# A change to a kernel

A Trainium2 kernel in Tile for eight cores. Each change is traced through the code before it is run; then its result is given, and at the end why.

## The inputs

From the reference program:

~~~python
kernel_name = 'mk_flamingo_gated_d1_seqx_r4_15c073'
~~~

The reference program's inputs, by name, type and shape, before any split over the cores:

~~~text
x: bfloat16 [4, 1024, 256]
ctx_1024: bfloat16 [4, 77, 256]
fside_1xSxS2_0: bfloat16 [1, 1024, 77]
g_xattn: bfloat16 [1]
g_ffn: bfloat16 [1]
L0_xattn_W1: bfloat16 [256, 256]
L0_xattn_b1: bfloat16 [256]
L0_xattn_W2: bfloat16 [256, 256]
L0_xattn_b2: bfloat16 [256]
L0_ffn_router_w: bfloat16 [256, 8]
L0_ffn_router_b: bfloat16 [8]
L0_ffn_w1: bfloat16 [8, 256, 2048]
L0_ffn_w2: bfloat16 [8, 1024, 256]
~~~

## The kernel

This version passes the check below.

~~~python
import concourse.bass as bass
from concourse import mybir, dve_ops
from concourse.libnrt import PhysicalAddress, get_dma_mask_from_physical, logical_to_physical_core_id
BF = mybir.dt.bfloat16
F32 = mybir.dt.float32
F16 = mybir.dt.float16
I16 = mybir.dt.int16
ALU = mybir.AluOpType
ACTF = mybir.ActivationFunctionType
AX = mybir.AxisListType
ENG = mybir.EngineType
BIG = 3.3895313892515355e38
GROUPS = [list(range(8))]
def input_shard_spec():
    return {
        "x": (("core_a", "core_b"), "hbm", None),
        "ctx_1024": (("core_a", "core_b"), None, None),
        "fside_1xSxS2_0": (None, "hbm", None),
    }
def kernel(tc, ins, outs):
    nc = tc.nc
    V, S, G, T = nc.vector, nc.scalar, nc.gpsimd, nc.tensor
    w1_d, w2_d = ins["L0_ffn_w1"], ins["L0_ffn_w2"]
    with tc.sbuf_pool(name="sb", bufs=1) as sb:
        def mk(name, shape, dt=F32, **k):
            return sb.tile(shape, dt, name=name, **k)
        fin = mk("fin", [128, 4, 256], BF)
        every = mk("every", [128, 8, 4, 256], BF)
        x2 = mk("x2", [128, 4, 256])
        x2n = mk("x2n", [128, 4, 256], BF)
        coef2 = mk("coef2", [128, 4])
        P = mk("P", [128, 4, 512], BF)
        PT = mk("PT", [128, 4, 4, 128], BF)
        yc = mk("yc", [128, 3 * 576], BF)
        idb = mk("idb", [128, 128], BF)
        ones = mk("ones", [128, 128], BF)
        gt = mk("gt", [128, 2])
        with tc.manual_schedule(engines={ENG.PE, ENG.DVE, ENG.Activation, ENG.Pool, ENG.SP}):
            body(tc, nc, V, S, G, T, ins, mk, sb, w1_d, w2_d, fin, x2, x2n, coef2, P, PT, yc, idb, ones, gt)
        ov = outs[0].rearrange("b (h p c) d -> p (b h) c d", h=2, c=4)
        with tc.collective(replica_groups=GROUPS, shared_outs=[every[:]], sems=4) as cc:
            for arm in tc.SwitchCoreId([ENG.Pool, ENG.SP, ENG.Activation], n=128):
                r = arm.logical % 8
                base = arm.logical - r
                phys = [logical_to_physical_core_id(base + q) for q in range(8)]
                if r != 0:
                    pa = PhysicalAddress.from_phys(phys[0], node_id=arm.pa.node_id)
                    mask = get_dma_mask_from_physical(phys[r], phys[0])
                    for c in range(4):
                        cc.remote_dma(every[:, r, c, :], fin[:, c, :], remote_sem=cc.sems[c], pid=pa.pnc, routing_id=pa.rid, dma_engine_mask=mask)
                else:
                    cc.wait_entry_barrier(synchronizes=[every[:]])
                    inc = sum(bin(get_dma_mask_from_physical(phys[q], phys[0])).count("1") for q in range(1, 8))
                    nc.scalar.dma_start(out=ov[:, 0], in_=fin[:])
                    for c in range(4):
                        cc.wait_inc(cc.sems[c], inc, acquire=[every[:, 1:8, c, :]])
                        eng = nc.sync if c % 2 == 0 else nc.scalar
                        eng.dma_start(out=ov[:, 1:8, c, :], in_=every[:, 1:8, c, :])
def body(tc, nc, V, S, G, T, ins, mk, sb, w1_d, w2_d, fin, x2, x2n, coef2, P, PT, yc, idb, ones, gt):
    x_d, ctx_d, mask_d = ins["x"], ins["ctx_1024"], ins["fside_1xSxS2_0"]
    cxx = mk("cxx", [77, 264], BF)
    W1 = mk("W1", [128, 2, 256], BF)
    W2 = mk("W2", [128, 2, 256], BF)
    x = mk("x", [128, 4, 256], BF)
    mask = mk("mask", [128, 4, 77], BF)
    brow = mk("brow", [1, 512], BF)
    Rw = mk("Rw", [128, 2, 8], BF)
    rowc = mk("rowc", [1, 10], BF)
    ctx = cxx[:, 0:256]
    S.preload_act_table_set("natural_log_exp_and_others")
    nc.sync.dma_start(out=ctx, in_=ctx_d[0])
    nc.scalar.dma_start(out=W1[:], in_=ins["L0_xattn_W1"].rearrange("(k p) d -> p k d", p=128))
    nc.sync.dma_start(out=W2[:], in_=ins["L0_xattn_W2"].rearrange("(k p) d -> p k d", p=128))
    nc.scalar.dma_start(out=x[:], in_=x_d[0].rearrange("(p c) d -> p c d", c=4))
    nc.sync.dma_start(out=brow[:, 0:256], in_=ins["L0_xattn_b1"].rearrange("(o e) -> o e", o=1))
    nc.sync.dma_start(out=brow[:, 256:512], in_=ins["L0_xattn_b2"].rearrange("(o e) -> o e", o=1))
    nc.scalar.dma_start(out=mask[:], in_=mask_d[0].rearrange("(p c) d -> p c d", c=4))
    nc.scalar.dma_start(out=Rw[:], in_=ins["L0_ffn_router_w"].rearrange("(k p) e -> p k e", p=128))
    consts = {e: {v: e.to_reg(v) for v in vs} for e, vs in ((T, (1,)), (S, (1, 2, 256)), (V, (1, 2, 256, 512, 576)))}
    zz = mk("zz", [128, 256], BF)
    xsb = mk("xsb", [128, 3 * 576], BF)
    tri = mk("tri", [128, 128], BF)
    iot = mk("iot", [128, 512], F16)
    epsc = mk("epsc", [128, 1])
    segm = mk("segm", [128, 4, 8])
    ec = mk("ec", [128, 33], BF)
    V.memset(zz[:], 0.0)
    V.memset(ones[:], 1.0)
    V.memset(epsc[:], 1e-5)
    V.memset(segm[:], 1.0)
    V.memset(segm[:, :, 0:1], 0.0)
    V.memset(ec[:, 0:1], 0.0)
    G.memset(yc[:], 0.0)
    V.memset(xsb[:, 512:576], 0.0)
    V.memset(xsb[:, 1088:1728], 0.0)
    G.affine_select(out=idb[:], in_=ones[:], pattern=[[-1, 128]], compare_op=ALU.is_equal, fill=0.0, base=0, channel_multiplier=1)
    G.dma_start(out=rowc[:, 0:8], in_=ins["L0_ffn_router_b"].rearrange("(o e) -> o e", o=1))
    G.dma_start(out=rowc[:, 8:9], in_=ins["g_xattn"].rearrange("(o e) -> o e", o=1))
    G.dma_start(out=rowc[:, 9:10], in_=ins["g_ffn"].rearrange("(o e) -> o e", o=1))
    G.affine_select(out=tri[:], in_=ones[:], pattern=[[1, 128]], compare_op=ALU.is_gt, fill=0.0, base=0, channel_multiplier=-1)
    G.iota(iot[:], pattern=[[1, 512]], base=0, channel_multiplier=0, allow_small_or_imprecise_dtypes=True)
    w1 = [mk(f"w1_{e}", [128, 2, 2048], BF) for e in range(8)]
    w2 = [mk(f"w2_{e}", [128, 8, 256], BF) for e in range(8)]
    for e in range(8):
        nc.sync.dma_start(out=w1[e][:], in_=w1_d[e].rearrange("(k p) h -> p k h", p=128))
        nc.sync.dma_start(out=w2[e][:], in_=w2_d[e].rearrange("(f p) d -> p f d", p=128))
    with tc.psum_pool(name="psA", bufs=1) as pA:
        def pt(name):
            return pA.tile([128, 4, 128], BF, name=name, tag="t", bufs=2)
        def ptf(name):
            return pA.tile([128, 512], F32, name=name, tag="t", bufs=2)
        def pm(name):
            return pA.tile([128, 512], F32, name=name, tag="m", bufs=2)
        def mm(out, l, r, start=False, stop=True):
            T.matmul(out, l, r, start=start, stop=stop, skip_group_check=True)
        t_c = pt("t_c")
        m_h = pm("m_h")
        av = [pA.tile([128, 512], F32, name=f"av{c}") for c in range(4)]
        ex, cb, sm, tb = av[0][:, 272:274], av[0][:, 280:357], av[1][:, 272:320], av[2]
        def warm(n, dst=None):
            dst = av[3][:, 0:256] if dst is None else dst
            for _ in range(n):
                mm(dst, zz[:, 0:128], zz[:], start=True)
        warm(10)
        ctxT = mk("ctxT", [128, 2, 77], BF)
        W1T = mk("W1T", [128, 2, 256], BF)
        W2T = mk("W2T", [128, 2, 256], BF)
        for k in range(2):
            T.transpose(t_c[:, k, 0:77], cxx[:, k * 128:(k + 1) * 128], idb[0:77, 0:77])
        S.copy(ctxT[:], t_c[:, 0:2, 0:77])
        for W, WT, eng in ((W1, W1T, V.tensor_copy), (W2, W2T, S.copy)):
            t = pt("t_w")
            for k in range(2):
                for o in range(2):
                    T.transpose(t[:, k * 2 + o, :], W[:, o, k * 128:(k + 1) * 128], idb[:])
            eng(WT[:].rearrange("p k d -> p (k d)"), t[:].rearrange("p a b -> p (a b)"))
        warm(2)
        def split(name, m, scale=None):
            hi, lo = mk(name + "h", [128, 2, 77], BF), mk(name + "l", [128, 2, 77], BF)
            src = m[:, 0:154].rearrange("p (k n) -> p k n", k=2)
            if scale is None:
                S.copy(hi[:], src)
                V.tensor_tensor(lo[:], src, hi[:], ALU.subtract)
            else:
                S.activation(hi[:], src, ACTF.Copy, scale=scale)
                V.scalar_tensor_tensor(lo[:], src, scale, hi[:], ALU.mult, ALU.subtract)
            return hi, lo
        def part(m, w, r, start=False, stop=False):
            for o in range(2):
                for k in range(2):
                    mm(m[:, o * 77:(o + 1) * 77], w[:, k, o * 128:(o + 1) * 128], r[:, k, :], start=start and o == 0 and k == 0, stop=stop and k == 1)
        def bias(m, lo):
            for o in range(2):
                mm(m[:, o * 77:(o + 1) * 77], brow[0:1, lo + o * 128:lo + (o + 1) * 128], ones[0:1, 0:77], stop=False)
        part(m_h, W1T, ctxT, start=True)
        bias(m_h, 0)
        for o in range(2):
            for k in range(2):
                mm(ex[:, o:o + 1], W1T[:, k, o * 128:(o + 1) * 128], ones[:, 0:1], start=(k == 0 and o == 0), stop=(k == 1))
        st = mk("st", [128, 4, 6])
        mv = mk("mv", [128, 4, 2])
        V.bn_stats(st[:, 0, :], x[:, 0, :])
        hh, hl = split("h", m_h)
        nm1 = mk("nm1", [128, 2])
        W1h = mk("W1h", [128, 2, 256], BF)
        W1l = mk("W1l", [128, 2, 256], BF)
        S.activation(nm1[:], ex, ACTF.Copy, scale=-1.0 / 256)
        for o in range(2):
            S.activation(W1h[:, o, :], W1[:, o, :], ACTF.Identity, bias=nm1[:, o:o + 1])
        def w1lo(o):
            V.scalar_tensor_tensor(W1l[:, o, :], W1[:, o, :], nm1[:, o:o + 1], W1h[:, o, :], ALU.add, ALU.subtract)
        xT = mk("xT", [128, 2, 4, 128], BF)
        bb = mk("bb", [128, 4, 128], BF)
        for j in range(4):
            mm(tb[:, j * 128:(j + 1) * 128], brow[0:1, j * 128:(j + 1) * 128], ones[0:1, :], start=True)
        tx = []
        for k in range(2):
            t = pt("t_x")
            for c in range(4):
                T.transpose(t[:, c, :], x[:, c, k * 128:(k + 1) * 128], idb[:])
            tx.append(t)
            if k == 0:
                m_kp = pm("m_kp")
                part(m_kp, W2T, hh, start=True)
                bias(m_kp, 256)
                part(m_kp, W2T, hl, stop=True)
        for c in range(1, 4):
            V.bn_stats(st[:, c, :], x[:, c, :])
        warm(2)
        kph, kpl = split("kp", m_kp, 1.0 / 16)
        S.copy(xT[:, 0], tx[0][:])
        w1lo(0)
        m_u = pm("m_u")
        part(m_u, W2, kph, start=True)
        part(m_u, W2, kpl, stop=True)
        mm(sm[:, 0:10], ones[0:1, :], rowc[:], start=True)
        for k in range(2):
            mm(sm[:, 16:24], ones[:], Rw[:, k, :], stop=(k == 1))
        warm(2)
        w1lo(1)
        uh, ul = split("u", m_u)
        for c in range(4):
            V.bn_aggr(mv[:, c, :], st[:, c, :])
        V.tensor_copy(xT[:, 1], tx[1][:])
        S.copy(bb[:].rearrange("p a b -> p (a b)"), tb[:])
        m_M = pm("m_M")
        part(m_M, W1h, uh, start=True)
        part(m_M, W1h, ul)
        part(m_M, W1l, uh, stop=True)
        terms = [(bb[:, 2 + o, :], t_[:, o, :]) for t_ in (kph, kpl) for o in range(2)]
        terms += [(bb[:, o, :], t_[:, o, :]) for t_ in (uh, ul) for o in range(2)]
        for i, (l, r) in enumerate(terms):
            mm(cb, l, r, start=(i == 0), stop=(i == 7))
        lnv = mk("lnv", [128, 4])
        nrs = mk("nrs", [128, 4])
        std = mk("std", [128, 4, 1])
        mh, ml = split("M", m_M)
        S.activation(lnv[:], mv[:, :, 1], ACTF.Ln, bias=epsc[:])
        S.activation(std[:, :, 0], lnv[:], ACTF.Exp, scale=0.5)
        S.activation(nrs[:], lnv[:], ACTF.Exp, scale=-0.5)
        smb = mk("smb", [128, 32])
        S.copy(smb[:, 0:10], sm[:, 0:10])
        S.copy(smb[:, 16:24], sm[:, 16:24])
        mcb = mk("mcb", [128, 4, 77])
        mc = mk("mc", [128, 4, 77])
        V.tensor_tensor(mcb[:], mask[:], cb.rearrange("p (o n) -> p o n", o=1).to_broadcast([128, 4, 77]), ALU.add)
        G.tensor_scalar(nrs[:], nrs[:], -1.0, None, ALU.mult)
        sps = pm("m_s")
        spv = sps[:, 0:308].rearrange("p (c n) -> p c n", c=4)
        for c in range(4):
            for k in range(2):
                mm(spv[:, c, :], xT[:, k, c, :], mh[:, k, :], start=(k == 0 and c == 0), stop=False)
        for c in range(4):
            for k in range(2):
                mm(spv[:, c, :], xT[:, k, c, :], ml[:, k, :], stop=(k == 1))
        Rp = mk("Rp", [128, 2, 8])
        Rh = mk("Rh", [128, 2, 8], BF)
        Rl = mk("Rl", [128, 2, 8], BF)
        crl = mk("crl", [77, 8], BF)
        gq = mk("gq", [128, 2])
        sc = mk("sc", [128, 4, 77])
        nmx = mk("nmx", [128, 4])
        pe = mk("pe", [128, 4, 77])
        ssum = mk("ssum", [128, 4])
        rbs = smb[:, 0:8].rearrange("p (o e) -> p o e", o=1)
        G.tensor_scalar(gq[:], smb[:, 8:10], 40.0, -40.0, ALU.min, ALU.max)
        G.tensor_scalar(smb[:, 16:24], smb[:, 16:24], -1.0 / 256, None, ALU.mult)
        for k in range(2):
            G.tensor_tensor(Rp[:, k, :], smb[:, 16:24], Rw[:, k, :], ALU.add)
        G.tensor_copy(Rh[:], Rp[:])
        G.tensor_tensor(Rl[:], Rp[:], Rh[:], ALU.subtract)
        S.activation(gq[:], gq[:], ACTF.Exp, scale=-2.0)
        for c in range(4):
            V.tensor_scalar(mc[:, c, :], mcb[:, c, :], std[:, c, :], None, ALU.mult)
            V.custom_op(dve_ops.TENSOR_TENSOR_REDUCE_ADD_MIN, out=sc[:, c, :], in0=spv[:, c, :], in1=mc[:, c, :],
                        s0=BIG, s1=nrs[:, c:c + 1], accum_out=nmx[:, c:c + 1])
        warm(5)
        cr = ptf("cr")
        for k in range(2):
            mm(cr[0:77, 0:8], ctxT[:, k, :], Rh[:, k, :], start=(k == 0), stop=False)
            mm(cr[0:77, 0:8], ctxT[:, k, :], Rl[:, k, :], stop=(k == 1))
        for c in range(4):
            S.activation(pe[:, c, :], sc[:, c, :], ACTF.Exp, scale=-1.0, bias=nmx[:, c:c + 1], accum_out=ssum[:, c:c + 1])
            if c == 0:
                S.copy(cxx[:, 256:264], cr[0:77, 0:8])
        V.tensor_tensor(crl[:], cr[0:77, 0:8], cxx[:, 256:264], ALU.subtract)
        for c in range(4):
            mm(av[c][:, 0:256], idb[:], x[:, c, :], start=True, stop=False)
        zt = pm("m_z")
        zv = zt[:, 0:32].rearrange("p (c e) -> p c e", c=4)
        for c in range(4):
            for k in range(2):
                mm(zv[:, c, :], xT[:, k, c, :], Rh[:, k, :], start=(k == 0 and c == 0), stop=False)
                mm(zv[:, c, :], xT[:, k, c, :], Rl[:, k, :], stop=False)
        dmz = pm("dmz")
        rcs = mk("rcs", [128, 4, 1])
        rg = mk("rg", [128, 4, 1])
        V.tensor_scalar(gt[:], gq[:], 1.0, None, ALU.add)
        V.tensor_scalar(gq[:], gq[:], -1.0, 1.0, ALU.mult, ALU.add)
        V.reciprocal(gt[:], gt[:])
        V.tensor_tensor(gt[:], gt[:], gq[:], ALU.mult)
        warm(4, dmz[:, 0:256])
        V.reciprocal(rcs[:, :, 0], ssum[:])
        ph = mk("ph", [128, 4, 77], BF)
        pl = mk("pl", [128, 4, 77], BF)
        phT = mk("phT", [77, 4, 128], BF)
        plT = mk("plT", [77, 4, 128], BF)
        th, tl = pt("t_h"), pt("t_l")
        for q in range(2):
            cs = slice(2 * q, 2 * q + 2)
            V.scalar_tensor_tensor(ph[:, cs, :], pe[:, cs, :], gt[:, 0:1], rcs[:, cs, :].to_broadcast([128, 2, 77]), ALU.mult, ALU.mult)
            if q == 0:
                V.tensor_scalar(rg[:, :, 0], rcs[:, :, 0], gt[:, 0:1], None, ALU.mult)
        for c in range(4):
            V.scalar_tensor_tensor(pl[:, c, :], pe[:, c, :], rg[:, c, :], ph[:, c, :], ALU.mult, ALU.subtract)
        for q in range(2):
            cs = slice(2 * q, 2 * q + 2)
            for c in range(2 * q, 2 * q + 2):
                T.transpose(th[0:77, c, :], ph[:, c, :], idb[:])
            S.copy(phT[:, cs, :], th[0:77, cs, :])
            for c in range(2 * q, 2 * q + 2):
                T.transpose(tl[0:77, c, :], pl[:, c, :], idb[:])
            if q == 0:
                S.copy(plT[:, cs, :], tl[0:77, cs, :])
            else:
                V.tensor_copy(plT[:, cs, :], tl[0:77, cs, :])
        st2 = mk("st2", [128, 4, 6])
        mv2 = mk("mv2", [128, 4, 2])
        for c in range(4):
            mm(av[c][:, 0:256], phT[:, c, :], cxx[:, 0:256], stop=False)
            mm(av[c][:, 0:256], plT[:, c, :], cxx[:, 0:256])
            mm(zv[:, c, :], phT[:, c, :], cxx[:, 256:264], stop=False)
            mm(zv[:, c, :], plT[:, c, :], cxx[:, 256:264], stop=False)
            mm(zv[:, c, :], phT[:, c, :], crl[:])
            V.bn_stats(st2[:, c, :], av[c][:, 0:256])
        for c in range(4):
            V.bn_aggr(mv2[:, c, :], st2[:, c, :])
        rs2 = mk("rs2", [128, 4, 1])
        nmr = mk("nmr", [128, 4])
        S.activation(rs2[:, :, 0], mv2[:, :, 1], ACTF.Ln, bias=epsc[:])
        S.activation(rs2[:, :, 0], rs2[:, :, 0], ACTF.Exp, scale=-0.5)
        dmy = ptf("dmy")
        warm(14, dmy[:, 0:256])
        lg = mk("lg", [128, 4, 8])
        lm = mk("lm", [128, 4, 1])
        eq = mk("eq", [128, 4, 8])
        cu = mk("cu", [128, 4, 8])
        oh = mk("oh", [128, 8, 4], BF)
        ge = mk("ge", [128, 4, 8])
        gs = mk("gs", [128, 4])
        V.tensor_tensor(lg[:], zv, rs2[:].to_broadcast([128, 4, 8]), ALU.mult)
        V.scalar_tensor_tensor(nmr[:], mv2[:, :, 0], -1.0, rs2[:, :, 0], ALU.mult, ALU.mult)
        V.tensor_tensor(lg[:], lg[:], rbs.to_broadcast([128, 4, 8]), ALU.add)
        V.tensor_reduce(out=lm[:, :, 0], in_=lg[:], axis=AX.X, op=ALU.max)
        for c in range(4):
            S.activation(x2n[:, c, :], av[c][:, 0:256], ACTF.Identity, bias=nmr[:, c:c + 1], scale=rs2[:, c, :])
        V.tensor_tensor(eq[:], lg[:], lm[:].to_broadcast([128, 4, 8]), ALU.is_equal)
        V.tensor_tensor_scan(cu[:].rearrange("p c e -> p (c e)"), segm[:].rearrange("p c e -> p (c e)"), eq[:].rearrange("p c e -> p (c e)"), 0.0, ALU.mult, ALU.add)
        V.scalar_tensor_tensor(oh[:].rearrange("p e c -> p c e"), cu[:], 1.0, eq[:], ALU.is_equal, ALU.mult)
        ohf = oh[:].rearrange("p e c -> p (e c)")
        V.tensor_tensor_scan(ec[:, 1:33], ones[:, 0:32], ohf, 0.0, ALU.mult, ALU.add)
        V.tensor_tensor(ge[:], lg[:], lm[:].to_broadcast([128, 4, 8]), ALU.subtract)
        cnt = ptf("cnt")
        mm(cnt[:, 0:32], tri[:], ohf, start=True, stop=False)
        mm(cnt[:, 0:32], ones[:], ec[:, 0:32])
        mm(cnt[:, 64:97], ones[:], ec[:])
        warm(3, dmy[:, 0:256])
        bss = mk("bss", [1, 36])
        nn = mk("nn", [1, 8])
        big = mk("big", [1, 1], mybir.dt.int32)
        b4 = bss[:].rearrange("p (e c) -> p e c", c=4)
        slo = mk("slo", [128, 8, 4])
        slot = mk("slot", [128, 4])
        V.tensor_tensor(slo[:], cnt[:, 0:32].rearrange("p (e c) -> p e c", e=8), oh[:], ALU.mult)
        V.tensor_reduce(out=slot[:], in_=slo[:].rearrange("p e c -> p c e"), axis=AX.X, op=ALU.add)
        S.copy(bss[:, 0:33], cnt[0:1, 64:97])
        G.tensor_tensor(nn[:], b4[:, 1:9, 0], b4[:, 0:8, 0], ALU.subtract)
        for c in range(4):
            V.tensor_scalar(P[:, c, :], iot[:], slot[:, c:c + 1], None, ALU.is_equal)
            if c == 2:
                V.tensor_reduce(out=big[:], in_=nn[:], axis=AX.X, op=ALU.max)
        S.activation(ge[:], ge[:], ACTF.Exp)
        S.preload_act_table_set("silu_and_others")
        io = mk("io", [1, 32], I16)
        go = mk("go", [1, 8])
        ov = mk("ov", [1, 8])
        G.tensor_scalar(io[:, 8:16], nn[:], 1.0, 256.0, ALU.max, ALU.min)
        G.tensor_copy(io[:, 0:8], b4[:, 0:8, 0])
        G.tensor_scalar(io[:, 16:24], nn[:], -256.0, 1.0, ALU.add, ALU.max)
        G.tensor_scalar(ov[:], nn[:], 256.0, None, ALU.is_gt)
        G.tensor_scalar(go[:], b4[:, 0:8, 0], -256.0, None, ALU.add)
        G.tensor_tensor(go[:], go[:], ov[:], ALU.mult)
        G.tensor_scalar(io[:, 24:32], go[:], 512.0, None, ALU.add)
        for k in range(2):
            xs = pm(f"xs{k}")
            for c in range(4):
                mm(xs[:], x2n[:, c, k * 128:(k + 1) * 128], P[:, c, :], start=(c == 0), stop=(c == 3))
            S.copy(xsb[:, k * 576:k * 576 + 512], xs[:])
            for c in range(k, k + 1 + 2 * k):
                S.copy(x2[:, c, :], av[c][:, 0:256])
        warm(10, dmy[:, 0:256])
    def regs(eng, nm, lo):
        r = [eng.alloc_register(f"{nm}{i}") for i in range(8)]
        eng.load(r, io[0:1, lo:lo + 8])
        return r
    def shp(eng, nr, base, stride=None):
        cv = consts[eng]
        sr = [eng.shape_register(base + i) for i in range(8)]
        for i in range(0, 8, 4):
            eng.move_shape(sr[i:i + 4], [[(cv[1], nr[j])] + ([(cv[stride], cv[2])] if stride else []) for j in range(i, i + 4)])
        return sr
    why = "prefix sums of 512 one-hot tokens lie in range"
    xr = [mk(f"xr{e}", [128, 2, 576], BF) for e in range(8)]
    nbig = nc.values_load(big[0:1, 0:1], engines=[ENG.PE, ENG.DVE, ENG.Activation], min_val=0, max_val=512, skip_runtime_bounds_check_because=why)
    semx = [tc.alloc_semaphore(f"semx{e}") for e in range(8)]
    semy = tc.alloc_semaphore("semy")
    CAP = 256
    def experts(tg, nlo, olo, mid):
        nT = regs(T, "nT" + tg, nlo)
        shT = shp(T, nT, 0)
        nV = regs(V, "nV" + tg, nlo)
        oV = regs(V, "oV" + tg, olo)
        shF = shp(V, nV, 8, 576)
        oV = [nc.s_assert_within(V.snap(r), 0, 512, skip_runtime_bounds_check_because=why) for r in oV]
        nS = regs(S, "nS" + tg, nlo)
        shS = shp(S, nS, 0, CAP)
        def fetch(e):
            with tc.tile_critical(done={(semx[e], 1): [xsb, xr[e]]}):
                V.custom_op(
                    dve_ops.TENSOR_SCALAR_MUL_SAT,
                    out=xr[e][:, :, 0:CAP].shape_from_register(shF[e]),
                    in0=xsb[:, bass.ds(oV[e], 1152)].rearrange("p (k n) -> p k n", k=2)[:, :, 0:CAP].shape_from_register(shF[e]),
                    s0=1.0, s1=1.0, imm2=BIG,
                ).then_inc(semx[e], 1)
        fetch(0)
        shV = shp(V, nV, 0)
        shY = shp(V, nV, 16, CAP)
        with tc.psum_pool(name="psC" + tg, bufs=1, reuse_waits="tile") as pC:
            units = [(e, f) for e in range(8) for f in range(4)]
            hs, yt = {}, {}
            def first(u):
                e, fu = units[u]
                sh = shT[e]
                a = pC.tile([128, 2, CAP], F32, name="a" + tg, tag="ag", bufs=6)
                g = pC.tile([128, 2, CAP], F32, name="g" + tg, tag="ag", bufs=6)
                for dst, base in ((a, 0), (g, 1024)):
                    for j in range(2):
                        col = base + (fu * 2 + j) * 128
                        for k in range(2):
                            T.matmul(dst[:, j, :].shape_from_register(sh), w1[e][:, k, col:col + 128], xr[e][:, k, 0:CAP].shape_from_register(sh), start=(k == 0), stop=(k == 1))
                sl = sb.tile([128, 2, CAP], BF, name="sl" + tg, tag="sl", bufs=3)
                h = sb.tile([128, 2, CAP], BF, name="h" + tg, tag="h", bufs=3)
                S.activation(sl[:].shape_from_register(shS[e]), a[:].shape_from_register(shS[e]), ACTF.Silu)
                for j in range(2):
                    V.custom_op(dve_ops.TENSOR_MUL_SAT, out=h[:, j, :].shape_from_register(shV[e]), in0=g[:, j, :].shape_from_register(shV[e]),
                                in1=sl[:, j, :].shape_from_register(shV[e]), s0=BIG, s1=-BIG)
                hs[u] = h
            def second(u):
                e, fu = units[u]
                sh = shT[e]
                if fu == 0:
                    yt[e] = pC.tile([128, 2, CAP], F32, name="y" + tg, tag="y", bufs=2)
                y = yt[e]
                for j in range(2):
                    for dk in range(2):
                        f = fu * 2 + j
                        T.matmul(y[:, dk, :].shape_from_register(sh), w2[e][:, f, dk * 128:(dk + 1) * 128], hs[u][:, j, :].shape_from_register(sh),
                                 start=(f == 0 and dk == 0), stop=(f == 7), skip_group_check=True)
                if fu == 3:
                    with tc.tile_critical(done={(semy, 1): [y, yc]}):
                        V.custom_op(
                            dve_ops.TENSOR_SCALAR_MUL_SAT,
                            out=yc[:, bass.ds(oV[e], 1152)].rearrange("p (k n) -> p k n", k=2)[:, :, 0:CAP].shape_from_register(shF[e]),
                            in0=y[:].shape_from_register(shY[e]),
                            s0=1.0, s1=1.0, imm2=BIG,
                        ).then_inc(semy, 1)
            LA = 2
            for u in range(34):
                if u < 32:
                    first(u)
                    if units[u][1] == 0 and units[u][0] < 7:
                        fetch(units[u][0] + 1)
                if u >= LA:
                    second(u - LA)
                mid(u, pC)
    def build_PT(u, pC):
        if u in (10, 14, 18, 22):
            b = (u - 10) // 4
            t = pC.tile([128, 4, 128], BF, name="ptp", tag="ag", bufs=6)
            for c in range(4):
                T.transpose(t[:, c, :], P[:, c, b * 128:(b + 1) * 128], idb[:])
            V.tensor_copy(PT[:, b], t[:])
        if u == 4:
            V.tensor_reduce(out=gs[:], in_=ge[:], axis=AX.X, op=ALU.add)
            V.reciprocal(coef2[:], gs[:])
            V.tensor_scalar(coef2[:], coef2[:], gt[:, 1:2], None, ALU.mult)
    def unsort(tg):
        with tc.psum_pool(name="psD" + tg, bufs=1, reuse_waits="tile") as pD:
            ys = mk("ys" + tg, [128, 4, 256], BF)
            yT = [pD.tile([128, 2, 256], BF, name=f"yT{tg}{q}") for q in range(2)]
            for b in range(4):
                for dk in range(2):
                    T.transpose(yT[b // 2][:, b % 2, dk * 128:(dk + 1) * 128], yc[:, dk * 576 + b * 128:dk * 576 + (b + 1) * 128], idb[:])
            S.copy(ys[:, 0:2, :], yT[0][:])
            V.tensor_copy(ys[:, 2:4, :], yT[1][:])
            for c in range(4):
                o = pD.tile([128, 256], F32, name="o" + tg, tag="o", bufs=4)
                for b in range(4):
                    T.matmul(o[:], PT[:, b, c, :], ys[:, b, :], start=(b == 0), stop=(b == 3))
                V.scalar_tensor_tensor(fin[:, c, :], o[:], coef2[:, c:c + 1], x2[:, c, :], ALU.mult, ALU.add)
    experts("A", 8, 0, build_PT)
    unsort("A")
    with tc.If(nbig > CAP):
        experts("B", 16, 24, lambda u, p: None)
        unsort("B")
~~~

## The check

Each version is built for the chip and then run in the instruction-level simulator with its race detector on. The run must end, and the outputs must be finite and agree with the reference within bounds. A version can fail by a data race, a semaphore race, a deadlock, NaN or inf, wrong values, a read of memory that it has not written, or a refusal by the build. The simulator fills memory that was never written with NaN and refuses most reads of bytes that still belong to an earlier tile. Tile gives a tile its slot at its first write; tiles of one tag take their slots in the order in which the code first writes them, while other ready work may be reordered; a deadlock over slots is found when the kernel is built. The race detector takes semaphore waits and drains, with what follows from them, as order. Queue order serves between TensorE's matmuls and transposes, except in the row-tile case below; on another engine it does not order a compute instruction's write after an earlier compute instruction's read, whatever the distance. It also counts as data races, when nothing orders them, two engines on one PSUM bank and 32-partition quadrant, reads included; two matmuls from different row tiles of one tiling mode into one bank and quadrant; and two Pool instructions in which different Q7 cores both read or both write the same 16 partitions, the cores being counted from each operand's start partition. A wait on an engine's compute instruction covers its earlier compute instructions. Most reads of SBUF or PSUM bytes last written under another tensor's name are refused, padding included.

## Change 1, to the kernel above

~~~diff
--- before.py
+++ after.py
@@ -39,7 +39,7 @@
             body(tc, nc, V, S, G, T, ins, mk, sb, w1_d, w2_d, fin, x2, x2n, coef2, P, PT, yc, idb, ones, gt)
         ov = outs[0].rearrange("b (h p c) d -> p (b h) c d", h=2, c=4)
         with tc.collective(replica_groups=GROUPS, shared_outs=[every[:]], sems=4) as cc:
-            for arm in tc.SwitchCoreId([ENG.Pool, ENG.SP, ENG.Activation], n=128):
+            for arm in tc.SwitchCoreId([ENG.Pool, ENG.SP], n=128):
                 r = arm.logical % 8
                 base = arm.logical - r
                 phys = [logical_to_physical_core_id(base + q) for q in range(8)]
@@ -51,11 +51,10 @@
                 else:
                     cc.wait_entry_barrier(synchronizes=[every[:]])
                     inc = sum(bin(get_dma_mask_from_physical(phys[q], phys[0])).count("1") for q in range(1, 8))
-                    nc.scalar.dma_start(out=ov[:, 0], in_=fin[:])
+                    nc.sync.dma_start(out=ov[:, 0], in_=fin[:])
                     for c in range(4):
                         cc.wait_inc(cc.sems[c], inc, acquire=[every[:, 1:8, c, :]])
-                        eng = nc.sync if c % 2 == 0 else nc.scalar
-                        eng.dma_start(out=ov[:, 1:8, c, :], in_=every[:, 1:8, c, :])
+                        nc.sync.dma_start(out=ov[:, 1:8, c, :], in_=every[:, 1:8, c, :])
 def body(tc, nc, V, S, G, T, ins, mk, sb, w1_d, w2_d, fin, x2, x2n, coef2, P, PT, yc, idb, ones, gt):
     x_d, ctx_d, mask_d = ins["x"], ins["ctx_1024"], ins["fside_1xSxS2_0"]
     cxx = mk("cxx", [77, 264], BF)
@@ -76,7 +75,7 @@
     nc.sync.dma_start(out=brow[:, 256:512], in_=ins["L0_xattn_b2"].rearrange("(o e) -> o e", o=1))
     nc.scalar.dma_start(out=mask[:], in_=mask_d[0].rearrange("(p c) d -> p c d", c=4))
     nc.scalar.dma_start(out=Rw[:], in_=ins["L0_ffn_router_w"].rearrange("(k p) e -> p k e", p=128))
-    consts = {e: {v: e.to_reg(v) for v in vs} for e, vs in ((T, (1,)), (S, (1, 2, 256)), (V, (1, 2, 256, 512, 576)))}
+    consts = {e: {v: e.to_reg(v) for v in vs} for e, vs in ((T, (1,)), (S, (1, 2, 512, 576)), (V, (1, 2, 576)))}
     zz = mk("zz", [128, 256], BF)
     xsb = mk("xsb", [128, 3 * 576], BF)
     tri = mk("tri", [128, 128], BF)
@@ -347,7 +346,6 @@
         warm(3, dmy[:, 0:256])
         bss = mk("bss", [1, 36])
         nn = mk("nn", [1, 8])
-        big = mk("big", [1, 1], mybir.dt.int32)
         b4 = bss[:].rearrange("p (e c) -> p e c", c=4)
         slo = mk("slo", [128, 8, 4])
         slot = mk("slot", [128, 4])
@@ -357,20 +355,11 @@
         G.tensor_tensor(nn[:], b4[:, 1:9, 0], b4[:, 0:8, 0], ALU.subtract)
         for c in range(4):
             V.tensor_scalar(P[:, c, :], iot[:], slot[:, c:c + 1], None, ALU.is_equal)
-            if c == 2:
-                V.tensor_reduce(out=big[:], in_=nn[:], axis=AX.X, op=ALU.max)
         S.activation(ge[:], ge[:], ACTF.Exp)
         S.preload_act_table_set("silu_and_others")
-        io = mk("io", [1, 32], I16)
-        go = mk("go", [1, 8])
-        ov = mk("ov", [1, 8])
-        G.tensor_scalar(io[:, 8:16], nn[:], 1.0, 256.0, ALU.max, ALU.min)
+        io = mk("io", [1, 16], I16)
+        G.tensor_scalar(io[:, 8:16], nn[:], 1.0, None, ALU.max)
         G.tensor_copy(io[:, 0:8], b4[:, 0:8, 0])
-        G.tensor_scalar(io[:, 16:24], nn[:], -256.0, 1.0, ALU.add, ALU.max)
-        G.tensor_scalar(ov[:], nn[:], 256.0, None, ALU.is_gt)
-        G.tensor_scalar(go[:], b4[:, 0:8, 0], -256.0, None, ALU.add)
-        G.tensor_tensor(go[:], go[:], ov[:], ALU.mult)
-        G.tensor_scalar(io[:, 24:32], go[:], 512.0, None, ALU.add)
         for k in range(2):
             xs = pm(f"xs{k}")
             for c in range(4):
@@ -391,89 +380,89 @@
         return sr
     why = "prefix sums of 512 one-hot tokens lie in range"
     xr = [mk(f"xr{e}", [128, 2, 576], BF) for e in range(8)]
-    nbig = nc.values_load(big[0:1, 0:1], engines=[ENG.PE, ENG.DVE, ENG.Activation], min_val=0, max_val=512, skip_runtime_bounds_check_because=why)
     semx = [tc.alloc_semaphore(f"semx{e}") for e in range(8)]
     semy = tc.alloc_semaphore("semy")
-    CAP = 256
-    def experts(tg, nlo, olo, mid):
-        nT = regs(T, "nT" + tg, nlo)
-        shT = shp(T, nT, 0)
-        nV = regs(V, "nV" + tg, nlo)
-        oV = regs(V, "oV" + tg, olo)
-        shF = shp(V, nV, 8, 576)
-        oV = [nc.s_assert_within(V.snap(r), 0, 512, skip_runtime_bounds_check_because=why) for r in oV]
-        nS = regs(S, "nS" + tg, nlo)
-        shS = shp(S, nS, 0, CAP)
-        def fetch(e):
-            with tc.tile_critical(done={(semx[e], 1): [xsb, xr[e]]}):
-                V.custom_op(
-                    dve_ops.TENSOR_SCALAR_MUL_SAT,
-                    out=xr[e][:, :, 0:CAP].shape_from_register(shF[e]),
-                    in0=xsb[:, bass.ds(oV[e], 1152)].rearrange("p (k n) -> p k n", k=2)[:, :, 0:CAP].shape_from_register(shF[e]),
-                    s0=1.0, s1=1.0, imm2=BIG,
-                ).then_inc(semx[e], 1)
-        fetch(0)
-        shV = shp(V, nV, 0)
-        shY = shp(V, nV, 16, CAP)
-        with tc.psum_pool(name="psC" + tg, bufs=1, reuse_waits="tile") as pC:
-            units = [(e, f) for e in range(8) for f in range(4)]
-            hs, yt = {}, {}
-            def first(u):
-                e, fu = units[u]
-                sh = shT[e]
-                a = pC.tile([128, 2, CAP], F32, name="a" + tg, tag="ag", bufs=6)
-                g = pC.tile([128, 2, CAP], F32, name="g" + tg, tag="ag", bufs=6)
-                for dst, base in ((a, 0), (g, 1024)):
-                    for j in range(2):
-                        col = base + (fu * 2 + j) * 128
-                        for k in range(2):
-                            T.matmul(dst[:, j, :].shape_from_register(sh), w1[e][:, k, col:col + 128], xr[e][:, k, 0:CAP].shape_from_register(sh), start=(k == 0), stop=(k == 1))
-                sl = sb.tile([128, 2, CAP], BF, name="sl" + tg, tag="sl", bufs=3)
-                h = sb.tile([128, 2, CAP], BF, name="h" + tg, tag="h", bufs=3)
-                S.activation(sl[:].shape_from_register(shS[e]), a[:].shape_from_register(shS[e]), ACTF.Silu)
-                for j in range(2):
-                    V.custom_op(dve_ops.TENSOR_MUL_SAT, out=h[:, j, :].shape_from_register(shV[e]), in0=g[:, j, :].shape_from_register(shV[e]),
-                                in1=sl[:, j, :].shape_from_register(shV[e]), s0=BIG, s1=-BIG)
-                hs[u] = h
-            def second(u):
-                e, fu = units[u]
-                sh = shT[e]
-                if fu == 0:
-                    yt[e] = pC.tile([128, 2, CAP], F32, name="y" + tg, tag="y", bufs=2)
-                y = yt[e]
-                for j in range(2):
-                    for dk in range(2):
-                        f = fu * 2 + j
-                        T.matmul(y[:, dk, :].shape_from_register(sh), w2[e][:, f, dk * 128:(dk + 1) * 128], hs[u][:, j, :].shape_from_register(sh),
-                                 start=(f == 0 and dk == 0), stop=(f == 7), skip_group_check=True)
-                if fu == 3:
-                    with tc.tile_critical(done={(semy, 1): [y, yc]}):
-                        V.custom_op(
-                            dve_ops.TENSOR_SCALAR_MUL_SAT,
-                            out=yc[:, bass.ds(oV[e], 1152)].rearrange("p (k n) -> p k n", k=2)[:, :, 0:CAP].shape_from_register(shF[e]),
-                            in0=y[:].shape_from_register(shY[e]),
-                            s0=1.0, s1=1.0, imm2=BIG,
-                        ).then_inc(semy, 1)
-            LA = 2
-            for u in range(34):
-                if u < 32:
-                    first(u)
-                    if units[u][1] == 0 and units[u][0] < 7:
-                        fetch(units[u][0] + 1)
-                if u >= LA:
-                    second(u - LA)
-                mid(u, pC)
-    def build_PT(u, pC):
-        if u in (10, 14, 18, 22):
-            b = (u - 10) // 4
-            t = pC.tile([128, 4, 128], BF, name="ptp", tag="ag", bufs=6)
+    CAP = 512
+    def offs(eng, nm):
+        return [nc.s_assert_within(eng.snap(r), 0, 512, skip_runtime_bounds_check_because=why) for r in regs(eng, nm, 0)]
+    nT = regs(T, "nT", 8)
+    shT = shp(T, nT, 0)
+    nV = regs(V, "nV", 8)
+    shF = shp(V, nV, 8, 576)
+    oV = offs(V, "oV")
+    nS = regs(S, "nS", 8)
+    shS = shp(S, nS, 0)
+    def fetch(e):
+        with tc.tile_critical(done={(semx[e], 1): [xsb, xr[e]]}):
+            V.custom_op(
+                dve_ops.TENSOR_SCALAR_MUL_SAT,
+                out=xr[e][:, :, 0:CAP].shape_from_register(shF[e]),
+                in0=xsb[:, bass.ds(oV[e], 1152)].rearrange("p (k n) -> p k n", k=2)[:, :, 0:CAP].shape_from_register(shF[e]),
+                s0=1.0, s1=1.0, imm2=BIG,
+            ).then_inc(semx[e], 1)
+    fetch(0)
+    shV = shp(V, nV, 0)
+    oS = offs(S, "oS")
+    shYi = shp(S, nS, 8, 512)
+    shYo = shp(S, nS, 16, 576)
+    with tc.psum_pool(name="psC", bufs=1, reuse_waits="tile") as pC:
+        units = [(e, f) for e in range(8) for f in range(8)]
+        hs, yt = {}, {}
+        def first(u):
+            e, f = units[u]
+            sh = shT[e]
+            a = pC.tile([128, CAP], F32, name="a", tag="a", bufs=2)
+            g = pC.tile([128, CAP], F32, name="g", tag="g", bufs=4)
+            for dst, base in ((a, 0), (g, 1024)):
+                col = base + f * 128
+                for k in range(2):
+                    T.matmul(dst[:].shape_from_register(sh), w1[e][:, k, col:col + 128], xr[e][:, k, 0:CAP].shape_from_register(sh), start=(k == 0), stop=(k == 1))
+            sl = sb.tile([128, CAP], BF, name="sl", tag="sl", bufs=4)
+            h = sb.tile([128, CAP], BF, name="h", tag="h", bufs=8)
+            S.activation(sl[:].shape_from_register(shS[e]), a[:].shape_from_register(shS[e]), ACTF.Silu)
+            V.custom_op(dve_ops.TENSOR_MUL_SAT, out=h[:].shape_from_register(shV[e]), in0=g[:].shape_from_register(shV[e]),
+                        in1=sl[:].shape_from_register(shV[e]), s0=BIG, s1=-BIG)
+            hs[u] = h
+        def second(u):
+            e, f = units[u]
+            sh = shT[e]
+            if f == 0:
+                yt[e] = pC.tile([128, 2, CAP], F32, name="y", tag="y", bufs=1)
+            y = yt[e]
+            for dk in range(2):
+                T.matmul(y[:, dk, :].shape_from_register(sh), w2[e][:, f, dk * 128:(dk + 1) * 128], hs[u][:].shape_from_register(sh),
+                         start=(f == 0), stop=(f == 7), skip_group_check=True)
+            if f == 7:
+                with tc.tile_critical(done={(semy, 1): [y, yc]}):
+                    S.activation(
+                        yc[:, bass.ds(oS[e], 1152)].rearrange("p (k n) -> p k n", k=2)[:, :, 0:CAP].shape_from_register(shYo[e]),
+                        y[:].shape_from_register(shYi[e]), ACTF.Copy).then_inc(semy, 1)
+        def build_PT(b):
+            t = pC.tile([128, 4, 128], BF, name="ptp", tag="g", bufs=4)
             for c in range(4):
                 T.transpose(t[:, c, :], P[:, c, b * 128:(b + 1) * 128], idb[:])
             V.tensor_copy(PT[:, b], t[:])
-        if u == 4:
-            V.tensor_reduce(out=gs[:], in_=ge[:], axis=AX.X, op=ALU.add)
-            V.reciprocal(coef2[:], gs[:])
-            V.tensor_scalar(coef2[:], coef2[:], gt[:, 1:2], None, ALU.mult)
+        LA = 4
+        for u in range(64 + LA + 1):
+            if u < 64:
+                first(u)
+                if units[u][1] == 1 and units[u][0] < 7:
+                    fetch(units[u][0] + 1)
+            w = u - LA
+            if w >= 0:
+                if w < 64 and units[w][1] == 0:
+                    pass
+                elif w - 1 < 64 and units[w - 1][1] == 0:
+                    second(w - 1)
+                    second(w)
+                elif w < 64:
+                    second(w)
+            if u in (20, 28, 36, 44):
+                build_PT((u - 20) // 8)
+            if u == 6:
+                V.tensor_reduce(out=gs[:], in_=ge[:], axis=AX.X, op=ALU.add)
+                V.reciprocal(coef2[:], gs[:])
+                V.tensor_scalar(coef2[:], coef2[:], gt[:, 1:2], None, ALU.mult)
     def unsort(tg):
         with tc.psum_pool(name="psD" + tg, bufs=1, reuse_waits="tile") as pD:
             ys = mk("ys" + tg, [128, 4, 256], BF)
@@ -488,8 +477,4 @@
                 for b in range(4):
                     T.matmul(o[:], PT[:, b, c, :], ys[:, b, :], start=(b == 0), stop=(b == 3))
                 V.scalar_tensor_tensor(fin[:, c, :], o[:], coef2[:, c:c + 1], x2[:, c, :], ALU.mult, ALU.add)
-    experts("A", 8, 0, build_PT)
     unsort("A")
-    with tc.If(nbig > CAP):
-        experts("B", 16, 24, lambda u, p: None)
-        unsort("B")
~~~

### Trace

1. The hunks in order.
 - Collective arms: the engine list loses Activation, and core 0's five output DMAs all go to `nc.sync`.
 - `consts`: S gets 1, 2, 512, 576. V loses 256 and 512.
 - `big`, `go`, `ov` and the overflow columns are dropped. `io` is [1, 16] and the count has no upper clamp.
 - `nbig`, `experts`, the `tc.If` and the second pass go. CAP becomes 512.
 - `offs` is new, with `oS`, `shYi` and `shYo` on ScalarE.
 - PSUM tags: `a` 2, `g` 4, `y` 1. SBUF tags: `sl` 4, `h` 8.
 - There are 64 units, LA = 4, and the second unit of each expert pair is delayed.
 - The `yc` write moves from V to S. `build_PT` uses tag `g`. `unsort` is called once.

2. Collective arms. Does any instruction in an arm still sit on Activation? `nc.scalar.dma_start` became `nc.sync.dma_start` for `fin`, and the loop's `eng` is now always `nc.sync`. `cc.remote_dma` names no engine, as before. The destinations `ov[:, 0]` and `ov[:, 1:8, c, :]` for c = 0..3 are disjoint, so their mutual order is irrelevant. The source `every[:, 1:8, c, :]` is covered by `cc.wait_inc(..., acquire=[every[:, 1:8, c, :]])` ahead of each DMA. `fin` is V's output and Tile waits for it on SP. Closed.

3. Constants and shape registers. `shp(T, nT, 0)` needs 1. `shp(V, nV, 8, 576)` needs 1, 2, 576, and `shp(V, nV, 0)` needs 1. `shp(S, nS, 0)` needs 1, `shp(S, nS, 8, 512)` needs 512 and 2, and `shp(S, nS, 16, 576)` needs 576 and 2. All are present. S uses shape registers 0..23, a range that V used before. General registers on S: 8 counts, 8 offsets, 8 snaps and 4 constants. V held a like set of 8 + 8 + 8 + 5 and passed, so the demand on one engine is not larger.

4. `io`. Columns 8:16 are max(nn, 1) and 0:8 the starts, both written by G. Readers ask for `lo` 8 and `lo` 0, within 16 columns. No line still names `big`, `go` or the tile `ov`; the `ov` in `kernel` is a different name. Counts run 1..512 and fit int16.

5. Ranges. With offset 512 and width 1152 the end is 1664, below 1728. An expert with no tokens at offset 512 reads `xsb` column 512, zeroed by `V.memset(xsb[:, 512:576], 0.0)`, and 1088, zeroed too. It writes `yc` columns 512 and 1088, which the unsort (columns below 512, and 576..1087) does not use. An empty expert at offset 100 writes a stray column that the next nonempty expert, later in e order, overwrites. The expert count sums to 512, so one pass covers every token.

6. PSUM. `a` is 512 fp32 = 2 KiB, one bank, times 2. `g` is one bank times 4, and `ptp` (4*128*2 = 1 KiB) pads to one bank. `y` is 2*512*4 = 4 KiB, two banks. The sum is 2 + 4 + 2 = 8, exactly full. Each matmul writes at most 512 columns in one bank. For `y[:, dk, :]` each dk has its own bank, so `start=(f == 0)` for both dk clears only its own bits; the Trainium skill's PSUM page confines the clearing to one 2 KiB bank. The old `dk == 0` condition is no longer needed.

7. Could the single `y` slot deadlock? Loop by hand. u = 0..3: first only. u = 4: w = 0, f = 0, pass. u = 5: w = 1, second(0) then second(1). u = 6: second(2). u = 11: w = 7, second(7) and S evicts y0. u = 12: w = 8, pass. u = 13: second(8) writes y1, waiting for the eviction. That eviction follows silu(11) on S, which needs first(11), issued on T before second(7). No later T instruction is needed. Last: u = 67, w = 63, second(63). u = 68: w = 64, `units[63][1]` is 7 and w < 64 is false, so nothing runs and no index exceeds 63. All 64 seconds run once each.

8. Other slots. first(u) on `a` waits for silu(u-2), earlier on S. `g(u)` waits for an h product four allocations back, earlier on V; at u = 20 `ptp` takes the slot after g(20), waiting on h(17), and its V copy follows h(20). `h(u)` replaces h(u-8): at u = 13 that is h(5), read by second(5) at u = 9. At u = 16, h(8) is read by second(8) at u = 13. `sl` depends only on V's earlier products. No cycle appears.

9. Fetch. At f = 1, `fetch(e+1)` enters V after h(8e+1), and first(8e+8) comes seven units later. T waits on `semx[e+1]`. `xr[e]` has its own tile, so no slot waits arise.

10. `yc` on ScalarE. Is the operand legal? The input is fp32 PSUM with [n, 2] at stride 512, and the output bf16 SBUF with [n, 2] at stride 576; the element counts agree. The Trainium skill's advanced-details page allows one instruction to read several PSUM banks. Copy is filler in every activation set, by its ScalarE page, so the loaded silu set serves. The old saturation is lost, but a finite y within bf16 range copies unchanged.

11. Semaphore `semy`. All eight increments now come from S, in FIFO order, one each, declared `done={(semy, 1): [y, yc]}`. A later touch of `y` or `yc` gets its wait from that entry: T's y(e+1), S's next `yc` write, and the unsort's reads. No other engine increments it. The first `yc` write also depends on G's memset, a tracked write.

12. Stale or unwritten bytes. T writes n columns of `a`, `g` and `y`; S and V read the same n under the same name. `sl` and `h` follow the same n. `xr` is fetched for n columns and read for n. `gs` and `coef2` are written at u = 6, before the unsort. `PT` blocks 0..3 come at u = 20, 28, 36, 44.

13. SBUF. `sl` and `h` grow from 6 KiB to 12 KiB, and the second `ys` (2 KiB) goes. The big tiles are w1 64, w2 32, every 16 and xr 18 KiB; with everything else the sum is near 195 KiB of about 208. This is not close to the limit.

14. Weighing. No certain or possible fault was found. The riskiest new access is S's register-shaped read of the two-bank `y` with its dynamic write to `yc`; it is closed by matching shapes [n, 2] and the `done` entry on `semy`. A residual doubt is the builder's handling of that ScalarE form. The forecast is a pass.

Verdict before the run: it passes the check (chance of passing: 77 in 100).

### Result

The version was refused by the build.

~~~text
ValueError: I-833 (InstActivation): outs[0] has shape_register set, so a simulator would take its shape from a compute shape register. bass and the compiler allow that only on ins[0] and outs[0] of a tensor_copy, tensor_scalar, activation or matmul on the Tensor, Scalar or Vector engine. A custom Vector op takes it on both sources if it runs in pairs, or on out, in0 and in1 if its one output has it, its perf modes are off and it has at most two free dimensions. It is never allowed inside an indirect pattern. With an offset in a register, only a custom op whose output has it takes it. Remove the field from that operand
~~~

## Trying a fix

The message refuses `outs[0]` of I-833, an `InstActivation`. An activation may take a shape register there, but with an offset in a register only a custom op whose output has the field may take it. The eviction of `y` is the only activation that combines both: its output is `yc[:, bass.ds(oS[e], 1152)]` with `shape_from_register(shYo[e])`. Moving that write from VectorE's `TENSOR_SCALAR_MUL_SAT` to `S.activation` set the fault off. The Silu writes `sl` at a fixed offset, and `fetch` is already a custom op with a shaped output, so neither repeats it. Both the token count and the start must stay dynamic, so removing the field would be wrong. The repair needs the custom op again, with `oV`, `shF`, and a VectorE input shape of stride 512.

~~~diff
--- before.py
+++ after.py
@@ -76,5 +76,5 @@
     nc.scalar.dma_start(out=mask[:], in_=mask_d[0].rearrange("(p c) d -> p c d", c=4))
     nc.scalar.dma_start(out=Rw[:], in_=ins["L0_ffn_router_w"].rearrange("(k p) e -> p k e", p=128))
-    consts = {e: {v: e.to_reg(v) for v in vs} for e, vs in ((T, (1,)), (S, (1, 2, 512, 576)), (V, (1, 2, 576)))}
+    consts = {e: {v: e.to_reg(v) for v in vs} for e, vs in ((T, (1,)), (S, (1,)), (V, (1, 2, 512, 576)))}
     zz = mk("zz", [128, 256], BF)
     xsb = mk("xsb", [128, 3 * 576], BF)
@@ -403,7 +403,5 @@
     fetch(0)
     shV = shp(V, nV, 0)
-    oS = offs(S, "oS")
-    shYi = shp(S, nS, 8, 512)
-    shYo = shp(S, nS, 16, 576)
+    shY = shp(V, nV, 16, CAP)
     with tc.psum_pool(name="psC", bufs=1, reuse_waits="tile") as pC:
         units = [(e, f) for e in range(8) for f in range(8)]
@@ -435,7 +433,10 @@
             if f == 7:
                 with tc.tile_critical(done={(semy, 1): [y, yc]}):
-                    S.activation(
-                        yc[:, bass.ds(oS[e], 1152)].rearrange("p (k n) -> p k n", k=2)[:, :, 0:CAP].shape_from_register(shYo[e]),
-                        y[:].shape_from_register(shYi[e]), ACTF.Copy).then_inc(semy, 1)
+                    V.custom_op(
+                        dve_ops.TENSOR_SCALAR_MUL_SAT,
+                        out=yc[:, bass.ds(oV[e], 1152)].rearrange("p (k n) -> p k n", k=2)[:, :, 0:CAP].shape_from_register(shF[e]),
+                        in0=y[:].shape_from_register(shY[e]),
+                        s0=1.0, s1=1.0, imm2=BIG,
+                    ).then_inc(semy, 1)
         def build_PT(b):
             t = pC.tile([128, 4, 128], BF, name="ptp", tag="g", bufs=4)
~~~

The write to `yc` regains the form that passed before: a custom op, its output shaped by `shF` at offset `oV`. VectorE again uses 24 shape registers and gains constant 512. The single `y` slot is freed after the product of unit 8e+11, whose matmuls precede the next `y` on TensorE, so no cycle arises. All `semy` increments stay on one engine. The residual risks are a two-bank custom-op read and some fault the build had not reached. A pass is likely. Chance of passing: 82 in 100.

The patched version passed the check.

The build now accepts the program and the check passes; the patched version was not run on a chip. The patch cures the fault: no activation carries a register offset with a register shape. It gives up one part of the change, the `yc` write on ScalarE, and keeps the single pass, the 512-column tiles and the single `y` slot. The run also shows that the check accepts the custom op's read of the two-bank `y`. The code shows no other place to mend.

## Why change 1 failed

The rule comes from the build message and is about pairing: on an activation, a register shape is legal by itself, but not together with a start held in a register. Before the change, each use of `bass.ds(oV[e], 1152)` was in a `V.custom_op` whose output carried the shape, both in `fetch` and in the write to `yc`. That form protected these lines.

On a chip. The build refuses this version, so no program exists and nothing reaches a chip.

The trace in hindsight. Step 10 went wrong. It asked whether the ScalarE operand was legal and answered from matching [n, 2] shapes, several banks per read and Copy being in every set. It never tested the register offset together with the register shape.

The printed kernel gave a warning. Everywhere `bass.ds(oV[e], 1152)` meets `shape_from_register`, the instruction is a `V.custom_op`; the Silu activation uses a shape register at a fixed offset only. The activation form was therefore without precedent, though the rule itself appears only in the message. Step 14 named this access as the riskiest and doubted the builder's handling of it, yet closed it with shapes and the `semy` entry, which concern data and order, not encoding.

Step 1 is wrong that "the second unit of each expert pair is delayed": the loop holds back `second` for an expert's first unit (f = 0) and runs it together with the one for f = 1, as step 7 traces. Steps 7 and 11 place the eviction on ScalarE, as change 1 does. In the patched version it is on VectorE, behind the product of unit 11 for the first expert, and the order stays free of a cycle. The counts of eight banks and 64 seconds recount correctly.

To carry over. When an access moves from a Vector custom op to another instruction, such as an activation, a copy or a matmul, check whether any operand, read or written, has both a register offset and a register shape; the build message allows that pair only on a custom op whose output carries the shape.
